# A change to a kernel

A Trainium2 kernel in raw Bass. Each change is traced through the code before it is run; then its result is given, and at the end why.

## The inputs

From the reference program:

~~~python
kernel_name = 'mk_lm_tower_d1_tok_ids768_r4_e3adf7'
~~~

The reference program's inputs, by name, type and shape:

~~~text
x: int32 [32, 128]
itok_BS_0_4999: int32 [32, 128]
mask_BS_i0_1: int32 [32, 128]
pos_BS: int32 [32, 128]
L0_tok_word_table: float32 [30522, 192]
L0_tok_domain_table: float32 [1250, 128]
L0_tok_pos_table: float32 [128, 192]
L0_tok_type_table: float32 [2, 192]
L0_tok_proj_w: float32 [192, 128]
L0_tok_proj_b: float32 [192]
L0_tok_ln_gamma: float32 [192]
L0_tok_ln_beta: float32 [192]
L0_attn_Wqr: float32 [192, 192]
L0_attn_Wqi: float32 [192, 192]
L0_attn_Wkr: float32 [192, 192]
L0_attn_Wki: float32 [192, 192]
L0_attn_Wv: float32 [192, 192]
L0_ffn_ln1_w: float32 [192]
L0_ffn_ln1_b: float32 [192]
L0_ffn_ln2_w: float32 [192]
L0_ffn_ln2_b: float32 [192]
L0_ffn_attn_qkv_w: float32 [192, 576]
L0_ffn_attn_qkv_b: float32 [576]
L0_ffn_attn_proj_w: float32 [192, 192]
L0_ffn_attn_proj_b: float32 [192]
L0_ffn_w_g: float32 [192, 8]
L0_ffn_exp_fc_w: float32 [8, 192, 768]
L0_ffn_exp_fc_b: float32 [8, 1, 768]
L0_ffn_exp_proj_w: float32 [8, 768, 192]
L0_ffn_exp_proj_b: float32 [8, 1, 192]
~~~

## The kernel

This version passes the check below. Parts that the changes do not touch are left out, as marked.

~~~python
from contextlib import ExitStack
import concourse.bass as bass
from concourse import mybir
F32 = mybir.dt.float32
F32R = mybir.dt.float32r
BF16 = mybir.dt.bfloat16
I32 = mybir.dt.int32
U32 = mybir.dt.uint32
ALU = mybir.AluOpType
ACT = mybir.ActivationFunctionType
AX = mybir.AxisListType
SEQS, SEQ, HID = 32, 128, 192
REST = HID - 128
TOKENS = SEQS * SEQ
HEADS, HEAD_DIM = 12, 16
GROUP = 4
GROUPS = SEQS // GROUP
BLOCKS = 3
JOBS = GROUP * BLOCKS
EXPERTS, TOPK, FF = 8, 2, 768
FF_CHUNKS = FF // 128
CAP = (TOPK * 5 * TOKENS) // (4 * EXPERTS)
CAP += CAP % 2
SLOTS = EXPERTS * CAP
# ... lines 25 to 27 left out
WORD_EPS, LN_EPS = 1e-12, 1e-5
STEPS = 16
RING = 3
SCORE_SLOT = {"mag": 2, "cau": 3}
EXP_SLOT = 4
MAG_PROJ = (3, 7, 12, 12, 13, 13, 14, 14, 15)
MAG_VALUE = (9, 14)
CAU_PROJ = (2, 4, 6, 8, 10, 12)
CAU_VALUE = (5, 8, 11, 14)
def back_fills(at):
    fills = [("probT", at)] if 0 <= at < JOBS else []
    return fills + [("ctx", s) for s in range(GROUP) if at == 3 * s + 5]
def magnitude_fills(at):
    fills = back_fills(at - STEPS)
    fills += [("proj", k) for k in range(9) if at == MAG_PROJ[k] - STEPS]
    fills += [("value", k) for k in range(2) if at == MAG_VALUE[k] - STEPS]
    fills += [("domT", 0), ("domT", 1)] if at == 1 - 2 * STEPS else []
# ... lines 45 to 58 stand in the diff
FIRST_PASS, LAST_PASS = -2, 2 * GROUPS + 1
PASSES = range(FIRST_PASS, LAST_PASS + 1)
def group_of(p, away):
    g = p + away
    return g if 0 <= g < 2 * GROUPS else None
def fills_of(p, slot):
    some = []
    for away in (-1, -2, 0, 1, 2):
# ... lines 67 to 73 stand in the diff
    for _slot in range(STEPS):
        for _g, _f in fills_of(_p, _slot):
            PLACE[_g, _f] = (len(PLACE) % RING, len(PLACE) // RING)
FILLS = len(PLACE)
class Phase:
    def __init__(self, sem, name, values_per_fill):
        self.values_per_fill = values_per_fill
        self.high_done = sem(f"{name}_high_done")
        self.scores_full = sem(f"{name}_scores_full")
        self.scores_free = sem(f"{name}_scores_free")
        self.max_done = sem(f"{name}_max_done")
# ... lines 85 to 90 left out
        self.step = {}
        self.sem, self.name = sem, name
    def named(self, what):
        if what not in self.step:
            self.step[what] = self.sem(f"{self.name}_{what}")
        return self.step[what]
def tower_kernel(nc, ids, kinds, word_table, domain_table, pos_table, kind_rows, domain_w, mag_qk, mag_v,
                 causal_qk, causal_qk_b, causal_v, ln_cols, rows, out_w, gate_w, fc_w, fc_b, pj_w, pj_b, out):
    ctx = ExitStack()
    with ctx:
        def sb(name, shape, dt=F32):
            return ctx.enter_context(nc.sbuf_tensor(name, shape, dt))
        def pb(name, shape):
            return ctx.enter_context(nc.psum_tensor(name, shape, F32))
        def sem(name):
            return ctx.enter_context(nc.semaphore(name))
        token_in = nc.dram_tensor("token_in", [TOKENS, 256 + TOPK], F32, kind="Internal").ap()
# ... lines 108 to 110 left out
        resid = sb("resid", [128, SEQS, HID])
        xin = sb("xin", [128, SEQS, HID])
        logits = sb("logits", [128, SEQS, EXPERTS])
# ... lines 114 to 136 left out
        id_all = sb("id_all", [128, 3, SEQS], I32)
        id_now = sb("id_now", [128, 3, GROUP], I32)
        work = sb("work", [128, 4096])
        kind_f = xin[:, :, :].rearrange("p t d -> p (t d)")[0:3, 0:TOKENS]
# ... lines 141 to 151 left out
            k_of = [early(f"k{u}", [128, BLOCKS, GROUP, 2, 128]) for u in range(2)]
        low_hot_at = sb("low_hot", [128, BLOCKS * GROUP * 128], F32R)
        high_hot_at = sb("high_hot", [128, BLOCKS * GROUP * 128], F32R)
        fc_hi = sb("fc_hi", [128, 2, 2, FF], F32R)
        fc_lo = sb("fc_lo", [128, 2, 2, FF], F32R)
        vals_of = [vals[:, :, :, :], work[:, 2560:4096].rearrange("p (s h d) -> p s h d", s=GROUP, h=HEADS)]
        stats = sb("stats", [128, GROUP, 6])
        moments = sb("moments", [128, GROUP, 2])
        rstd = sb("rstd", [128, 6, GROUP])
        o_w = sb("o_w", [128, 2, HID])
        g_w = sb("g_w", [128, 2, EXPERTS])
# ... lines 163 to 174 stand in the diff
        one_f = sb("one_f", [128, TOPK * SEQS])
        token_no = work[:, 1472:1536]
        scratch = work[:, 0:1536].rearrange("p (a n) -> p a n", n=256)
        best = scratch[:, 0, :].rearrange("p (t e) -> p t e", e=8)
        best_at = scratch[:, 1, :].bitcast(U32).rearrange("p (t e) -> p t e", e=8)
        choice = sb("choice", [128, TOPK, SEQS])
        hot = scratch[:, 2, :].bitcast(BF16).rearrange("p (t e) -> p t e", e=EXPERTS)
        rank_e = work[:, 768:1280].rearrange("p (t e) -> p t e", e=EXPERTS)
        rank = sb("rank", [128, TOPK, SEQS])
        keep = sb("keep", [128, TOPK, SEQS])
        slot_f = work[:, 1280:1472].rearrange("p (a n) -> p a n", a=3)
# ... lines 186 to 188 left out
        PAIRS_AT_ONCE, HOT_RING = 4, 3
# ... lines 190 to 203 left out
        weight = sb("weight", [128, SEQS, TOPK])
        gap = sb("gap", [128, 3, SEQS])
        fc_bias = sb("fc_bias", [128, EXPERTS, FF_CHUNKS])
        mag = Phase(sem, "mag", 2)
        cau = Phase(sem, "cau", 1)
        phase_of = lambda n: (mag, n) if n < GROUPS else (cau, n - GROUPS)
        ring_full = [sem(f"ring_full{i}") for i in range(RING)]
        ring_free = [sem(f"ring_free{i}") for i in range(RING)]
# ... lines 212 to 298 left out
        def _(sp):
            def load(dst, src, done=const_loaded):
                sp.dma_start(dst, src).then_inc(done, 16)
# ... lines 302 to 336 left out
            sp.wait_ge(cau.pv_done, JOBS * GROUPS + 2)
# ... lines 338 to 351 left out
            for i in range(OUT_RING):
                sp.wait_ge(y_stored[i], 16 * EXPERTS * CAP_TILES // OUT_RING)
            sp.wait_ge(resid_stored, 16 * GROUPS)
        @blk.gpsimd
        def _(pool):
# ... lines 357 to 379 left out
            def power(n, src, dst, eps, p, name):
                k = p.named(name + "_eps")
                gp.tensor_scalar(dst, src, eps, None, ALU.add).then_inc(k, 1)
                pool.wait_ge(k, n + 1)
                gp.tensor_tensor(dst, dst, half[:, 0:dst.shape[1]], ALU.pow).then_inc(p.named(name), 1)
# ... lines 385 to 430 left out
            def move_rows():
                pool.wait_ge(map_ready, 1)
                slots_at_hand(0, slot_src, 0, 0, src_copied)
                pool.wait_ge(rows_stored, 2 * 16 * GROUPS)
# ... lines 435 to 438 left out
                pool.wait_ge(resid_stored, 16 * GROUPS)
# ... lines 440 to 458 left out
                with pool.Fori(1, EXPERTS // 2 - 1, 1) as r:
                    expert(r * 2, 0, True)
                    expert(r * 2 + 1, 1, True)
                expert(EXPERTS - 2, 0, True)
                expert(EXPERTS - 1, 1, False)
            def layer_norm_scales(g):
                n = g
                pool.wait_ge(cau.named("moments"), n + 1)
                power(n, moments[:, :, 1], rstd[:, 0, :], LN_EPS, cau, "first_rstd")
                k = cau.named("second_var")
                pool.wait_ge(cau.named("first_rstd"), n + 1)
                gp.tensor_tensor(rstd[:, 2, :], moments[:, :, 1], rstd[:, 0, :], ALU.mult).then_inc(k, 1)
                pool.wait_ge(k, 2 * n + 1)
                gp.tensor_tensor(rstd[:, 3, :], rstd[:, 2, :], rstd[:, 0, :], ALU.mult).then_inc(k, 1)
                pool.wait_ge(k, 2 * n + 2)
                power(n, rstd[:, 3, :], rstd[:, 1, :], LN_EPS, cau, "second_rstd")
# ... lines 475 to 481 stand in the diff
                                 ).then_inc(cau.named("resid_added"), 1)
                pool.wait_ge(cau.named("resid_added"), n + 1)
                pool.wait_ge(z_ready, n + 1)
                gp.tensor_copy(xin[:, n, :], z[:, s % 2, :]).then_inc(z_kept, 1)
            def one_pass(p):
                ready, before, coming, fetched = (group_of(p, away) for away in (-1, -2, 2, 3))
# ... lines 488 to 497 stand in the diff
                        layer_norm_scales(coming - GROUPS)
                    if fetched is not None and fetched < GROUPS:
                        gather_step(fetched, slot)
            for p in range(FIRST_PASS - 1, LAST_PASS + 1):
                one_pass(p)
            pool.wait_ge(cau.pv_done, JOBS * GROUPS + 2)
            gp.iota(number, pattern=[[1, 128]], base=0, channel_multiplier=0,
                    allow_small_or_imprecise_dtypes=True)
            gp.iota(token_no, pattern=[[0, TOPK], [128, SEQS]], base=1, channel_multiplier=1,
                    allow_small_or_imprecise_dtypes=True)
            gp.iota(spare_row[:, :], pattern=[[0, EXPERTS], [128, CAP_TILES]], base=TOKENS + 1, channel_multiplier=1,
# ... lines 509 to 511 left out
        def _(pe):
            for i in range(RING):
                pe.sem_inc(ring_free[i], 1)
            for p in (mag, cau):
# ... lines 516 to 518 left out
            def transpose(dst, src, n=128):
                return pe.transpose(dst, src, ident[0:n, 0:n])
            def split_product(dst, x, w_cols, v, begun=None):
                pairs = ((x[0], w_cols[0]), (x[0], w_cols[1]), (x[1], w_cols[0]), (x[2], w_cols[2]),
                         (x[2], w_cols[3]))
                for k, (a, w) in enumerate(pairs):
                    lhs, rhs = (a, w) if v else (w, a)
                    last = pe.matmul(dst, lhs, rhs, start=(k == 0), stop=(k == 4))
                    if begun is not None and k == 0:
                        last.then_inc(begun, 1)
                return last
            def taken_out(n, *fills):
                last = {}
                for f in fills:
                    i, use = PLACE[n, f]
                    last[i] = max(last.get(i, 0), use)
                for i, use in last.items():
                    pe.wait_ge(ring_free[i], use + 2)
            def fill(number, f):
                p, g = phase_of(number)
                i, n = PLACE[number, f]
                kind, s = f
                pe.wait_ge(ring_free[i], n + 1)
                dst = ps_ring[:, i, :]
                if kind == "xT":
                    pe.wait_ge(p.x_ready, GROUP * g + 2 * s + 2)
                    for t in range(2):
                        for c in range(2):
                            last = transpose(dst[:, 256 * t + 128 * c:256 * t + 128 * c + 128],
                                             xn[:, 2 * s + t, 128 * c:128 * c + 128])
                elif kind == "proj":
                    m, b = divmod(s, 3)
                    if s == 0:
                        taken_out(number, ("xT", 0), ("xT", 1))
                        if p is cau and g == 0:
                            pe.wait_ge(cau_w_split, 2)
                    col = slice(128 * b, 128 * b + 128)
                    last = split_product(dst, (x_hi[:, 0, :], x_lo[:, :], x_hi[:, 1, :]),
                                         (w_hi[:, 0, m, col], w_lo[:, 0, m, col], w_hi[:, 1, m, col],
                                          w_lo[:, 1, m, col]), False)
                elif kind == "value":
                    for t in range(p.values_per_fill):
                        k = 128 * (p.values_per_fill * s + t)
                        tok = slice(k, k + 128)
                        last = split_product(dst[:, HID * t:HID * t + HID],
                                             (x_hi[:, 0, tok], x_lo[:, tok], x_hi[:, 1, tok]),
                                             (v_hi[:, 0, :], v_lo[:, 0, :], v_hi[:, 1, :], v_lo[:, 1, :]), True)
                elif kind == "domT":
                    pe.wait_ge(dom_got, 16 * GROUP * (g + 1))
                    for t in range(2):
                        last = transpose(dst[:, 128 * t:128 * t + 128], got_dom[:, 2 * s + t, :])
                elif kind == "embed":
                    taken_out(number, ("domT", s))
                    pe.wait_ge(p.named("kinds_done"), 1)
                    for t in (2 * s, 2 * s + 1):
                        o = HID * (t % 2)
                        k = 128 * (GROUP * g + t)
                        pe.matmul(dst[:, o:o + HID], dom_t[:, t, :], dom_w[:, :], start=True, stop=False)
                        last = pe.matmul(dst[:, o:o + HID], kind_f[:, k:k + 128], kind_w[:, :],
                                         start=False, stop=True)
                elif kind == "ctxT":
                    pe.wait_ge(p.named("ctx_dup"), GROUP * g + s + 1)
                    transpose(dst[:, 0:128], ctx_n[:, 0:128])
                    last = transpose(dst[:, 128:256], ctx_n[:, 128:256])
                elif kind == "out":
                    taken_out(number, ("ctxT", s))
                    pe.matmul(dst[:, 0:HID], ctxn_t[:, 0, :], o_w[:, 0, :], start=True, stop=False)
                    last = pe.matmul(dst[:, 0:HID], ctxn_t[0:REST, 1, :], o_w[0:REST, 1, :],
                                     start=False, stop=True)
                elif kind == "zT":
                    pe.wait_ge(z_ready, GROUP * g + s + 1)
# ... lines 590 to 603 stand in the diff
                        last = transpose(dst[:, 128 * h:128 * h + 128], probs[:, s, h, :])
                elif kind == "ctx":
                    pe.wait_ge(p.ctx_copied, GROUP * g + s + 2)
                    for b in range(BLOCKS):
                        last = transpose(dst[:, 128 * b:128 * b + 128], ctx_t[:, b, :])
                last.then_inc(ring_full[i], 1)
            def scores(number, j):
                p, g = phase_of(number)
                q, k = q_of[number % 2], k_of[number % 2]
                s, b = divmod(j, 3)
                if j == 0:
                    taken_out(number, *[("proj", n) for n in range(9 if p is mag else 6)])
                for pair in range(2):
                    pe.wait_ge(p.scores_free, 2 * (JOBS * g + j) + pair + 1)
                    if p is cau and g == 0 and j == 0:
                        pe.wait_ge(mag.scores_free, 2 * JOBS * GROUPS + 2)
                    for h in (2 * pair, 2 * pair + 1):
                        r = slice(32 * h, 32 * h + 32)
                        if p is mag:
# ... lines 623 to 628 left out
            def values_product(number, j):
                p, g = phase_of(number)
                s, b = divmod(j, 3)
                i, n = PLACE[number, ("probT", j)]
                pe.wait_ge(ring_free[i], n + 2)
                if b == 0:
                    pe.wait_ge(p.ctx_copied, GROUP * g + s + 1)
                for h in range(4):
                    last = pe.matmul(ps_ctx[32 * h:32 * h + 32, 128 * b:128 * b + 128],
                                     vals_of[number % 2][:, s, 4 * b + h, :], prob_t[:, j % 2, h, :],
                                     start=True, stop=True, skip_group_check=True)
                last.then_inc(p.pv_done, 1)
            def one_pass(p):
                now, ready = group_of(p, 0), group_of(p, -1)
                for slot in range(STEPS):
                    fills = fills_of(p, slot)
                    if ready is not None and slot < JOBS:
                        fill(*fills.pop(0))
                    if now is not None and 0 <= slot - SCORE_SLOT[phase_of(now)[0].name] < JOBS:
                        scores(now, slot - SCORE_SLOT[phase_of(now)[0].name])
                    if ready is not None and 1 <= slot <= JOBS:
                        values_product(ready, slot - 1)
                    for n, f in fills:
# ... lines 652 to 663 left out
            for q in range(chunks):
                pe.wait_ge(hots_made, q + 1)
                k, at = divmod(q, chunks // TOPK)
# ... lines 667 to 678 left out
            def turn_x(e, c):
                t0, nt = CHUNKS[c]
                pe.wait_ge(x_loaded[c], e * (16 * nt) + 16 * nt)
                for m in range(t0 // 2, (t0 + nt) // 2):
                    i, n = turn_place(e, m)
                    pe.wait_ge(ex_turn_free[i], n + 1)
                    for t in (2 * m, 2 * m + 1):
                        for part in range(2):
                            at = 256 * (t % 2) + 128 * part
# ... lines 688 to 690 left out
            def first_layer(u, e, c):
# ... lines 692 to 697 left out
                tok = slice(0, 128 * nt)
                for f_ in range(FF_CHUNKS):
                    i = f_ % FC_RING
                    pe.wait_ge(gelu_done[i], e * 6 + 2 * c + f_ // FC_RING + 1)
                    col = slice(128 * f_, 128 * f_ + 128)
                    split_product(ps_scores[:, i, tok], (x_hi[:, 0, tok], x_lo[:, tok], x_hi[:, 1, tok]),
# ... lines 704 to 706 left out
            def second_layer(r, u, e, c):
# ... lines 708 to 712 left out
                for t in range(t0, t0 + nt):
                    i, n = y_place(e, t)
                    pe.wait_ge(y_free[i], n + 1)
                    tok = slice(128 * (t - t0), 128 * (t - t0) + 128)
                    for f_ in range(FF_CHUNKS):
                        last = pe.matmul(ps_y[i][:, 0:HID], hidden[:, c % 2, f_, tok], pj_w_sb[:, u, f_, :],
# ... lines 719 to 733 left out
            with pe.Fori(0, EXPERTS // 2 - 1, 1) as r:
                expert(r, 0, True)
                expert(r, 1, True)
            expert(EXPERTS // 2 - 1, 0, True)
            expert(EXPERTS // 2 - 1, 1, False)
        @blk.scalar
        def _(act):
            sc = nc.scalar
            def split_weights_high(loaded, done, m):
                act.wait_ge(loaded, 6 * 16)
                raw_qk, raw_v = raw_weights(m)
                sc.activation(w_hi[:, :, 0:m, :], raw_qk, ACT.Copy).then_inc(done, 1)
                sc.activation(v_hi[:, :, :], raw_v, ACT.Copy).then_inc(done, 1)
            def fill(number, f):
                p, g = phase_of(number)
# ... lines 749 to 755 stand in the diff
                tok = slice(128 * s, 128 * s + 128)
                if kind == "xT":
                    two = slice(256 * s, 256 * s + 256)
                    by_chunk = src.rearrange("p (s c t) -> p c s t", s=2, c=2)
                    if p is mag:
                        sc.activation(x_hi[:, :, two].rearrange("p c (s t) -> p c s t", s=2), by_chunk,
                                      ACT.Copy).then_inc(p.high_done, 1)
                    else:
                        if s > 0:
                            fi, fn = PLACE[number, ("xT", s - 1)]
                            act.wait_ge(ring_free[fi], fn + 2)
                        for c in range(2):
                            last = sc.activation(x_full[:, c, :].rearrange("p (s t) -> p s t", s=2),
                                                 by_chunk[:, c, :, :], ACT.Identity, bias=ln_c[:, 2 + c:3 + c],
                                                 scale=ln_c[:, c:c + 1])
                        last.then_inc(p.high_done, 1)
                elif kind == "proj":
                    m, b = divmod(s, 3)
                    q, k = q_of[number % 2], k_of[number % 2]
                    view = src.rearrange("p (s k) -> p s k", s=GROUP)
                    if p is mag:
                        sc.activation(q[:, b, :, :] if m == 0 else k[:, b, :, m - 1, :], view, ACT.Copy
                                      ).then_inc(ring_free[i], 1)
                    else:
                        if g >= 2:
                            act.wait_ge(cau.scores_full, 2 * JOBS * (g - 1))
                        sc.activation(q[:, b, :, :] if m == 0 else k[:, b, :, 0, :], view, ACT.Identity,
                                      bias=qk_b[:, s:s + 1]).then_inc(ring_free[i], 1)
                elif kind == "value":
                    if g >= 2:
                        act.wait_ge(mag.pv_done, JOBS * (g - 2) + 3 * (2 * s + 1) + 3 + 2)
                    sc.activation(vals_of[number % 2][:, 2 * s:2 * s + 2, :, 0:HEAD_DIM],
                                  src[:, 0:2 * HID].rearrange("p (s h d) -> p s h d", s=2, h=HEADS),
                                  ACT.Copy).then_inc(ring_free[i], 1)
                elif kind == "domT":
                    sc.activation(dom_t[:, 2 * s:2 * s + 2, :], src[:, 0:256].rearrange("p (s t) -> p s t", s=2),
                                  ACT.Copy).then_inc(ring_free[i], 1)
                elif kind == "ctxT":
                    sc.activation(ctxn_t, src[:, 0:256].rearrange("p (c t) -> p c t", c=2),
                                  ACT.Copy).then_inc(ring_free[i], 1)
                elif kind == "zT":
                    sc.activation(z_t[:, 0, tok], src[:, 0:128], ACT.Identity, bias=ln_c[:, 6:7],
# ... lines 798 to 806 stand in the diff
                                  ACT.Exp if p is mag else ACT.Copy).then_inc(ring_free[i], 1)
            def squares(g, j):
                act.wait_ge(mag.max_done, JOBS * g + j + 1)
                for pair in range(2):
                    act.wait_ge(mag.scores_full, 2 * (JOBS * g + j) + pair + 1)
                    h = slice(2 * pair, 2 * pair + 2)
                    sc.activation(square[:, j % 2, h, :, :].rearrange("p h m k -> p h (m k)"),
                                  ps_scores[:, h, 0:256], ACT.Square).then_inc(mag.scores_free, 1)
            def roots(g, s):
                act.wait_ge(mag.max_done, JOBS * g + 3 * s + 3 + 2)
                sc.activation(row_root[:, s, :], row_max[:, s, :], ACT.Sqrt, scale=1.0 / HEAD_DIM
                              ).then_inc(mag.named("max_root_done"), 1)
                for j in range(3 * s, 3 * s + 3):
                    sc.activation(probs[:, j, :, :], probs[:, j, :, :], ACT.Sqrt, scale=1.0 / HEAD_DIM
                                  ).then_inc(mag.named("root_done"), 1)
            def causal_exponentials(g, j):
                s, b = divmod(j, 3)
                act.wait_ge(cau.scores_free, 2 * (JOBS * g + j) + 2 + 2)
                for h in range(4):
                    last = sc.activation(probs[:, j, h, :], probs[:, j, h, :], ACT.Exp,
                                         bias=neg_max[:, s, 4 * b + h:4 * b + h + 1], scale=-1.0)
                last.then_inc(cau.shifted, 1)
            def copy_ctx(p, gb, s):
                act.wait_ge(p.pv_done, JOBS * gb + 3 * s + 3 + 2)
                sc.activation(ctx_t[:, :, :], ps_ctx[:, 0:384].rearrange("p (b q) -> p b q", b=3),
                              ACT.Copy).then_inc(p.ctx_copied, 1)
            def one_pass(p):
                now, ready = group_of(p, 0), group_of(p, -1)
                for slot in range(STEPS):
                    fills = fills_of(p, slot)
                    if ready is not None and slot < JOBS:
                        fill(*fills.pop(0))
                    if now is not None and now < GROUPS and 0 <= slot - SCORE_SLOT["mag"] < JOBS:
                        squares(now, slot - SCORE_SLOT["mag"])
                    if now is not None and now < GROUPS and slot >= 12:
                        roots(now, slot - 12)
                    if now is not None and now >= GROUPS and 0 <= slot - EXP_SLOT < JOBS:
                        causal_exponentials(now - GROUPS, slot - EXP_SLOT)
                    for n, f in fills:
                        fill(n, f)
                    if ready is not None and slot >= 3 and slot % 3 == 0 and slot // 3 <= GROUP:
                        copy_ctx(*phase_of(ready), slot // 3 - 1)
                if p == GROUPS - 2:
                    for f in (("proj", 8), ("value", 1)):
                        i, n = PLACE[GROUPS - 1, f]
# ... lines 852 to 858 left out
            sc.activation(gap[:, 1, :], gap[:, 0, :], ACT.Exp).then_inc(gap_exp, 1)
            for q in range(TOPK * SEQS // PAIRS_AT_ONCE):
                act.wait_ge(ones_made, q + 1)
                for j in range(PAIRS_AT_ONCE):
                    c = PAIRS_AT_ONCE * q + j
                    last = sc.activation(high_hot[:, q % HOT_RING, j, :], high_one[:, q % HOT_RING, j, :], ACT.Copy,
                                         scale=token_no[:, c:c + 1])
                last.then_inc(hots_made, 1)
            def expert_weights_high(e, u):
                act.wait_ge(raw_loaded, 48 * e + 48)
                apart(act)
                sc.activation(fc_hi[:, u, :, :], raw_fc, ACT.Copy).then_inc(fc_high, 1)
# ... lines 871 to 904 left out
            act.wait_ge(bias_loaded, 16 * (1 + EXPERTS))
# ... lines 906 to 913 left out
        def _(dve):
# ... lines 915 to 927 left out
            def fill(number, fl):
                p, g = phase_of(number)
                i, n = PLACE[number, fl]
                kind, s = fl
                src = ps_ring[:, i, :]
                free = ring_free[i]
                two = slice(256 * s, 256 * s + 256)
                hl = slice(REST, 128)
                if kind == "xT":
                    dve.wait_ge(p.high_done, 2 * g + s + 1)
                    if p is mag:
# ... lines 939 to 942 left out
                        ve.tensor_tensor(halves(x_hi[hl, 1, two]), by_chunk[hl, 1, :, :],
                                         halves(f(x_hi[hl, 1, two])), ALU.subtract).then_inc(free, 1)
                    else:
# ... lines 946 to 948 left out
                        ve.tensor_tensor(x_hi[hl, 1, two], x_full[hl, 1, :], f(x_hi[hl, 1, two]),
                                         ALU.subtract).then_inc(free, 1)
                elif kind == "proj" and p is mag and s in DVE_PROJ:
                    dve.wait_ge(ring_full[i], n + 1)
                    m, b = divmod(s, 3)
                    q, k = q_of[number % 2], k_of[number % 2]
                    ve.tensor_copy(q[:, b, :, :] if m == 0 else k[:, b, :, m - 1, :],
                                   src.rearrange("p (s k) -> p s k", s=GROUP)).then_inc(free, 1)
                elif kind == "value" and p is cau:
                    dve.wait_ge(ring_full[i], n + 1)
                    old, old_g = phase_of(number - 2)
                    dve.wait_ge(old.pv_done, JOBS * old_g + 3 * s + 3 + 2)
                    ve.tensor_tensor(vals_of[number % 2][:, s, :, 0:HEAD_DIM],
                                     src[:, 0:HID].rearrange("p (h d) -> p h d", h=HEADS),
                                     row_c[:, 2, :].rearrange("p (h d) -> p h d", h=HEADS),
                                     ALU.add).then_inc(free, 1)
                elif kind == "embed":
                    dve.wait_ge(ring_full[i], n + 1)
                    pair = got_word[:, 2 * s:2 * s + 2, :]
                    ve.tensor_tensor(pair, src[:, 0:2 * HID].rearrange("p (s d) -> p s d", s=2), pair,
                                     ALU.add).then_inc(free, 1)
                elif kind == "ctx":
                    t = GROUP * g + s
                    dve.wait_ge(ring_full[i], n + 1)
                    v = src[:, 0:384].rearrange("p (h x) -> p h x", x=32)
                    ve.reciprocal(recip[:, :], v[:, :, HEAD_DIM]).then_inc(p.recip_done, 1)
                    dve.wait_ge(p.recip_done, t + 1)
                    ve.tensor_tensor(ctx_n[:, 0:HID].rearrange("p (h d) -> p h d", h=HEADS), v[:, :, 0:HEAD_DIM],
                                     recip[:, :].unsqueeze(2).to_broadcast([128, HEADS, HEAD_DIM]),
                                     ALU.mult).then_inc(free, 1)
                    dve.wait_ge(free, n + 2)
                    if p is mag:
                        ve.tensor_tensor(resid[:, t, :], resid[:, t, :], ctx_n[:, 0:HID], ALU.add
                                         ).then_inc(p.ctx_done, 1)
                    else:
                        ve.tensor_copy(ctx_n[:, HID:256], ctx_n[:, 128:HID]).then_inc(p.named("ctx_dup"), 1)
                elif kind == "out":
                    t = GROUP * g + s
                    dve.wait_ge(ring_full[i], n + 1)
                    ve.tensor_tensor(out_b, src[:, 0:HID], row_c[:, 3, :], ALU.add).then_inc(free, 1)
                    dve.wait_ge(free, n + 2)
                    ve.tensor_tensor(xin[:, t, :], xin[:, t, :], out_b, ALU.add
                                     ).then_inc(p.named("layer_sum"), 1)
# ... lines 992 to 1010 stand in the diff
                s, b = divmod(j, 3)
                if number > 0:
                    i, n = PLACE[number - 1, ("probT", j)]
                    dve.wait_ge(ring_full[i], n + 1)
                for pair in range(2):
                    if p is mag:
                        dve.wait_ge(mag.scores_free, 2 * (JOBS * g + j) + pair + 1 + 2)
                    else:
                        dve.wait_ge(cau.scores_full, 2 * (JOBS * g + j) + pair + 1)
                    for h in (2 * pair, 2 * pair + 1):
                        if p is mag:
                            last = ve.tensor_tensor_reduce(out=probs[:, j, h, :], in0=square[:, j % 2, h, 0, :],
                                                           in1=square[:, j % 2, h, 1, :], scale=1.0,
                                                           scalar=-3.0e38, op0=ALU.add, op1=ALU.max,
                                                           accum_out=row_max[:, s, 4 * b + h:4 * b + h + 1])
                        else:
                            last = ve.tensor_tensor_reduce(out=probs[:, j, h, :], in0=ps_scores[:, h, 0:128],
                                                           in1=causal[:, :], scale=-(HEAD_DIM ** -0.5),
                                                           scalar=3.0e38, op0=ALU.add, op1=ALU.min,
                                                           accum_out=neg_max[:, s, 4 * b + h:4 * b + h + 1])
                    if p is cau:
                        last.then_inc(cau.scores_free, 1)
                if p is mag:
# ... lines 1034 to 1049 left out
            def group_moments(p, src, g, name):
                for s in range(GROUP):
                    last = ve.bn_stats(stats[:, s, :], src(s))
                last.then_inc(p.named(name + "_stats"), 1)
                dve.wait_ge(p.named(name + "_stats"), g + 1)
                for s in range(GROUP):
                    last = ve.bn_aggr(moments[:, s, :], stats[:, s, :])
                last.then_inc(p.named(name), 1)
            def scale_tile(dst, src, s, r):
                return ve.tensor_scalar(dst, src, moments[:, s, 0:1], rstd[:, r, s:s + 1], ALU.subtract, ALU.mult)
            def dup_view(a):
                return a.unsqueeze(1).to_broadcast([128, 2, REST])
            def embedding_step(g, slot):
# ... lines 1063 to 1065 left out
                elif slot == 4:
                    i, n = PLACE[g, ("embed", 1)]
                    dve.wait_ge(ring_free[i], n + 2)
# ... lines 1069 to 1075 left out
                elif slot in (7, 8):
                    i_row, op, src = ((0, ALU.mult, got_word[:, :, :]), (1, ALU.add, tiles))[slot - 7]
# ... lines 1078 to 1083 left out
                elif slot in (12, 13):
# ... lines 1085 to 1093 left out
            def x_free(number):
                if number > 0:
                    i, n = PLACE[number - 1, ("xT", 1)]
                    dve.wait_ge(ring_full[i], n + 1)
            def causal_input_step(g, slot):
                stats_done, in_done = cau.named("moments_stats"), cau.named("x_in")
# ... lines 1100 to 1105 left out
                elif slot == 4:
                    dve.wait_ge(stats_done, 2 * g + 2)
                    for s in range(GROUP):
                        last = ve.bn_aggr(moments[:, s, :], stats[:, s, :])
                    last.then_inc(cau.named("moments"), 1)
                elif slot in (7, 8):
                    if slot == 7:
                        dve.wait_ge(cau.named("moments"), g + 1)
                        dve.wait_ge(cau.named("first_rstd"), g + 1)
                    for s in (2 * (slot - 7), 2 * (slot - 7) + 1):
                        last = scale_tile(xin[:, GROUP * g + s, :], resid[:, GROUP * g + s, :], s, 0)
                    last.then_inc(in_done, 1)
                elif slot in (10, 11):
                    if slot == 10:
                        dve.wait_ge(in_done, 2 * g + 2)
                        dve.wait_ge(cau.named("second_rstd"), g + 1)
                        x_free(GROUPS + g)
                    for s in (2 * (slot - 10), 2 * (slot - 10) + 1):
                        t = GROUP * g + s
                        r = rstd[:, 1, s:s + 1]
                        ve.tensor_scalar(xn[:, s, 0:128], xin[:, t, 0:128], r, None, ALU.mult)
                        ve.tensor_scalar(xn[:, s, 128:256].rearrange("p (c d) -> p c d", c=2),
                                         dup_view(xin[:, t, 128:HID]), r, None, ALU.mult).then_inc(cau.x_ready, 1)
            count = [0]
            def step(ins):
# ... lines 1131 to 1150 stand in the diff
                        fill(n, fl)
                    if now is not None and now < GROUPS and slot >= 13:
                        for j in range(3 * (slot - 13), 3 * (slot - 13) + 3):
                            shift_rows(now, j)
# ... lines 1155 to 1162 stand in the diff
                        causal_input_step(coming - GROUPS, slot)
                if p == GROUPS - 2:
                    split_weights_low(cau_w_loaded, cau_w_high, cau_w_split, 2)
# ... lines 1166 to 1172 stand in the diff
                pairs = TOPK * SEQS
                dve.wait_ge(number_made, 1)
                ve.tensor_tensor(hot[:, :, :], number[:, 0:EXPERTS].unsqueeze(1).to_broadcast([128, pairs, EXPERTS]),
                                 chosen.unsqueeze(2).to_broadcast([128, pairs, EXPERTS]),
                                 ALU.is_equal).then_inc(hot_ready, 1)
                dve.wait_ge(gap_exp, 1)
                step(ve.tensor_scalar(gap[:, 2, :], gap[:, 1, :], 1.0, None, ALU.add))
                step(ve.reciprocal(weight[:, :, 0], gap[:, 2, :]))
                ve.tensor_tensor(weight[:, :, 1], gap[:, 1, :], weight[:, :, 0], ALU.mult).then_inc(weights_made, 1)
                dve.wait_ge(ranked, 1)
                dve.wait_ge(hot_ready, 1)
                total = ps_scores[:, 1, :].rearrange("p (t e) -> p t e", e=EXPERTS)
                for e in range(EXPERTS):
                    last = ve.tensor_tensor_scan(rank_e[:, :, e], one_f[:, :], total[:, :, e], 0.0,
                                                 ALU.mult, ALU.add)
                step(last)
                step(ve.tensor_tensor(rank_e[:, :, :], rank_e[:, :, :], total, ALU.subtract))
                step(ve.tensor_tensor(rank_e[:, :, :], rank_e[:, :, :],
                                      ps_scores[:, 0, :].rearrange("p (t e) -> p t e", e=EXPERTS), ALU.add))
                step(ve.tensor_tensor(rank_e[:, :, :], rank_e[:, :, :], hot[:, :, :], ALU.mult))
                ranks = rank[:, :, :].rearrange("p k t -> p (k t)")
                keeps = keep[:, :, :].rearrange("p k t -> p (k t)")
                step(ve.tensor_reduce(ranks, rank_e[:, :, :], AX.X, ALU.add))
                step(ve.tensor_scalar(keeps, ranks, float(CAP), None, ALU.is_lt))
                step(ve.tensor_scalar(slot_f[:, 0, :], keeps, -float(SLOTS), float(SLOTS), ALU.mult, ALU.add))
                step(ve.tensor_tensor(slot_f[:, 0, :], slot_f[:, 0, :], ranks, ALU.add))
                step(ve.scalar_tensor_tensor(out=slot_f[:, 0, :], in0=chosen, scalar=float(CAP),
                                             in1=slot_f[:, 0, :], op0=ALU.mult, op1=ALU.add))
                low_i, high_i, low, high = at_i[:, 0, :], at_i[:, 1, :], at_f[:, 0, :], at_f[:, 1, :]
                step(ve.tensor_copy(at_i[:, 2, :], slot_f[:, 0, :]))
                step(ve.tensor_scalar(low_i, at_i[:, 2, :], LOW - 1, None, ALU.bitwise_and))
                step(ve.tensor_scalar(high_i, at_i[:, 2, :], LOW.bit_length() - 1, None, ALU.logical_shift_right))
                step(ve.tensor_copy(low, low_i))
                step(ve.tensor_copy(high, high_i))
                for q in range(pairs // PAIRS_AT_ONCE):
                    if q >= HOT_RING:
                        dve.wait_ge(hots_used, q - HOT_RING + 1)
                    some = slice(PAIRS_AT_ONCE * q, PAIRS_AT_ONCE * (q + 1))
                    ve.tensor_tensor(low_hot[:, q % HOT_RING, :, :],
                                     number.unsqueeze(1).to_broadcast([128, PAIRS_AT_ONCE, LOW]),
                                     low[:, some].unsqueeze(2).to_broadcast([128, PAIRS_AT_ONCE, LOW]), ALU.is_equal)
                    ve.tensor_tensor(high_one[:, q % HOT_RING, :, :],
                                     number[:, 0:HIGH].unsqueeze(1).to_broadcast([128, PAIRS_AT_ONCE, HIGH]),
                                     high[:, some].unsqueeze(2).to_broadcast([128, PAIRS_AT_ONCE, HIGH]),
# ... lines 1217 to 1219 left out
                step(ve.tensor_copy(second, ps_scores[:, 3, 0:HIGH]))
                step(ve.tensor_tensor(token, second, ps_scores[:, 2, 0:HIGH], ALU.add))
# ... lines 1222 to 1227 left out
            def experts():
                dve.wait_ge(bias_loaded, 16 * (1 + EXPERTS))
# ... lines 1230 to 1234 left out
                def take_weights(e, u, c):
                    t0, nt = CHUNKS[c]
                    dve.wait_ge(x_loaded[c], e * (16 * nt) + 16 * nt)
                    first, second = slot_x[c][:, :, 256], slot_x[c][:, :, 257]
                    new, second_here = row_w[:, 0, 0:nt], slot_second[:, bass.ds(e * CAP_TILES + t0, nt)]
                    ve.tensor_tensor(new, second, first, ALU.subtract).then_inc(slot_w_step, 1)
# ... lines 1241 to 1245 left out
                    ve.tensor_tensor(slot_w[:, u, t0:t0 + nt], new, first, ALU.add).then_inc(slot_w_made, 1)
                def split_x(e, u, c):
# ... lines 1248 to 1250 left out
                    for m in range(t0 // 2, (t0 + nt) // 2):
                        tok = slice(128 * (2 * m - t0), 128 * (2 * m - t0) + 256)
                        dve.wait_ge(ex_whole, e * (CAP_TILES // 2) + m + 1)
                        ve.tensor_copy(x_hi[:, :, tok], x_full[:, :, :]).then_inc(ex_high, 1)
# ... lines 1255 to 1308 left out
def kernel(**inputs):
# ... lines 1310 to 1313 left out
    tok, attn, ffn = "L0_tok_", "L0_attn_", "L0_ffn_"
# ... lines 1315 to 1356 left out
~~~

## The check

Each version is built for the chip and then run in the instruction-level simulator with its race detector on. The run must end, and the outputs must be finite and agree with the reference within bounds. A version can fail by a data race, a semaphore race, a deadlock, NaN or inf, wrong values, a read of memory that it has not written, or a refusal by the build. The simulator fills memory that was never written with NaN and refuses most reads of bytes that still belong to an earlier tile. The race detector takes semaphore waits and drains, with what follows from them, as order. Queue order serves between TensorE's matmuls and transposes, except in the row-tile case below; on another engine it does not order a compute instruction's write after an earlier compute instruction's read, whatever the distance. It also counts as data races, when nothing orders them, two engines on one PSUM bank and 32-partition quadrant, reads included; two matmuls from different row tiles of one tiling mode into one bank and quadrant; and two Pool instructions in which different Q7 cores both read or both write the same 16 partitions, the cores being counted from each operand's start partition. A wait on an engine's compute instruction covers its earlier compute instructions. Most reads of SBUF or PSUM bytes last written under another tensor's name are refused, padding included.

## Change 1, to the kernel above

~~~diff
--- before.py
+++ after.py
@@ -45,14 +45,16 @@
     fills += [("embed", 0)] if at == 2 - 2 * STEPS else []
     fills += [("embed", 1)] if at == 3 - 2 * STEPS else []
     return fills + [("xT", k) for k in range(2) if at == k - STEPS]
-def causal_fills(at):
+LAGS = {"ctxT": 6, "out": 7, "scale": 8, "norm": 9, "zT": 10, "keep": 10, "logits": 11}
+LAST_LAGS = {"ctxT": 7, "out": 9, "scale": 10, "norm": 12, "zT": 13, "keep": 13, "logits": 15}
+def due(number, what, at):
+    k = at - (LAST_LAGS if number == 2 * GROUPS - 1 else LAGS)[what]
+    return k // 3 if k % 3 == 0 and 0 <= k // 3 < GROUP else None
+def causal_fills(number, at):
     fills = back_fills(at - STEPS)
-    for s in range(GROUP):
-        fills += [("ctxT", s)] if at == STEPS + 3 * s + 6 else []
-        fills += [("out", s)] if at == STEPS + 3 * s + 7 else []
-        fills += [("zT", s)] if at == STEPS + 3 * s + 10 else []
-    fills += [("logits", 0)] if at == 2 * STEPS + 4 else []
-    fills += [("logitsT", 0)] if at == 2 * STEPS + 5 else []
+    for what in ("ctxT", "out", "zT", "logits"):
+        s = due(number, what, at - STEPS)
+        fills += [(what, s)] if s is not None else []
     fills += [("proj", k) for k in range(6) if at == CAU_PROJ[k] - STEPS]
     fills += [("value", k) for k in range(4) if at == CAU_VALUE[k] - STEPS]
     return fills + [("xT", k) for k in range(2) if at == k - STEPS]
@@ -67,7 +69,7 @@
         g = group_of(p, away)
         if g is not None:
             at = STEPS * (p - g) + slot
-            some += [(g, f) for f in (magnitude_fills if g < GROUPS else causal_fills)(at)]
+            some += [(g, f) for f in (magnitude_fills(at) if g < GROUPS else causal_fills(g, at))]
     return some
 PLACE = {}
 for _p in PASSES:
@@ -163,12 +165,11 @@
         z = sb("z", [128, 2, HID])
         z_t = sb("z_t", [128, 2, GROUP * 128])
         dom_t = z_t[:, 0, :].rearrange("p (s t) -> p s t", s=GROUP)
-        gate_t = work[0:EXPERTS, 1536:2048]
         ctxn_t = work[:, 2048:2304].rearrange("p (c t) -> p c t", c=2)
         out_b = work[:, 2304:2304 + HID]
         x_full = sb("x_full", [128, 2, 256])
         z_stats = sb("z_stats", [128, 6])
-        z_moments = sb("z_moments", [128, 2])
+        z_moments = sb("z_moments", [128, 2, 2])
         number = work[:, 3840:3968]
         below = sb("below", [128, 128], BF16)
         ones_b = sb("ones_b", [128, 128], BF16)
@@ -475,7 +476,7 @@
             def z_scale(g, s):
                 n = GROUP * g + s
                 pool.wait_ge(cau.named("z_moments"), n + 1)
-                power(n, z_moments[:, 1:2], rstd[:, 4, 0:1], LN_EPS, cau, "z_rstd")
+                power(n, z_moments[:, s % 2, 1:2], rstd[:, 4 + s % 2, 0:1], LN_EPS, cau, "z_rstd")
             def keep_z(g, s):
                 n = GROUP * g + s
                 gp.tensor_tensor(resid[:, n, :], resid[:, n, :], xin[:, n, :], ALU.add
@@ -488,10 +489,10 @@
                 for slot in range(STEPS):
                     for n, at in ((ready, slot), (before, slot + STEPS)):
                         if n is not None and n >= GROUPS:
-                            if at >= 8 and (at - 8) % 3 == 0 and (at - 8) // 3 < GROUP:
-                                z_scale(n - GROUPS, (at - 8) // 3)
-                            if at >= 10 and (at - 10) % 3 == 0 and (at - 10) // 3 < GROUP:
-                                keep_z(n - GROUPS, (at - 10) // 3)
+                            if due(n, "scale", at) is not None:
+                                z_scale(n - GROUPS, due(n, "scale", at))
+                            if due(n, "keep", at) is not None:
+                                keep_z(n - GROUPS, due(n, "keep", at))
                     if coming is not None and coming < GROUPS:
                         embedding_norm(coming, slot)
                     elif coming is not None and slot == 6:
@@ -590,14 +591,11 @@
                     transpose(dst[:, 0:128], z[:, s % 2, 0:128])
                     last = transpose(dst[0:REST, 128:256], z[:, s % 2, 128:HID])
                 elif kind == "logits":
-                    taken_out(number, ("zT", GROUP - 1))
-                    pe.matmul(dst[0:EXPERTS, :], g_w[:, 0, :], z_t[:, 0, :], start=True, stop=False)
-                    last = pe.matmul(dst[0:EXPERTS, :], g_w[0:REST, 1, :], z_t[0:REST, 1, :],
+                    taken_out(number, ("zT", s))
+                    tok = slice(128 * s, 128 * s + 128)
+                    pe.matmul(dst[:, 0:EXPERTS], z_t[:, 0, tok], g_w[:, 0, :], start=True, stop=False)
+                    last = pe.matmul(dst[:, 0:EXPERTS], z_t[0:REST, 1, tok], g_w[0:REST, 1, :],
                                      start=False, stop=True)
-                elif kind == "logitsT":
-                    taken_out(number, ("logits", s))
-                    for t in range(GROUP):
-                        last = transpose(dst[:, 8 * t:8 * t + 8], gate_t[:, 128 * t:128 * t + 128], EXPERTS)
                 elif kind == "probT":
                     pe.wait_ge(p.shifted, JOBS * g + s + 1)
                     for h in range(4):
@@ -749,7 +747,7 @@
                 i, n = PLACE[number, f]
                 kind, s = f
                 src = ps_ring[:, i, :]
-                if kind in ("embed", "out", "logitsT", "ctx") or (kind == "value" and p is cau) or (
+                if kind in ("embed", "out", "logits", "ctx") or (kind == "value" and p is cau) or (
                         kind == "proj" and p is mag and s in DVE_PROJ):
                     return
                 act.wait_ge(ring_full[i], n + 1)
@@ -798,9 +796,6 @@
                                   scale=ln_c[:, 4:5]).then_inc(z_used, 1)
                     sc.activation(z_t[0:REST, 1, tok], src[0:REST, 128:256], ACT.Identity,
                                   bias=ln_c[0:REST, 7:8], scale=ln_c[0:REST, 5:6]).then_inc(ring_free[i], 1)
-                elif kind == "logits":
-                    sc.activation(gate_t, src[0:EXPERTS, :],
-                                  ACT.Copy).then_inc(ring_free[i], 1)
                 elif kind == "probT":
                     act.wait_ge(p.pv_done, JOBS * g + s + 1)
                     sc.activation(prob_t[:, s % 2, :, :], src.rearrange("p (h q) -> p h q", h=4),
@@ -992,19 +987,22 @@
                     dve.wait_ge(p.named("layer_sum"), t + 1)
                     ve.bn_stats(z_stats[:, :], xin[:, t, :]).then_inc(p.named("z_stats"), 1)
                     dve.wait_ge(p.named("z_stats"), t + 1)
-                    ve.bn_aggr(z_moments[:, :], z_stats[:, :]).then_inc(p.named("z_moments"), 1)
-                elif kind == "logitsT":
+                    ve.bn_aggr(z_moments[:, s % 2, :], z_stats[:, :]).then_inc(p.named("z_moments"), 1)
+                elif kind == "logits":
+                    t = GROUP * g + s
                     dve.wait_ge(ring_full[i], n + 1)
-                    ve.tensor_copy(logits[:, GROUP * g:GROUP * g + GROUP, :],
-                                   src[:, 0:GROUP * EXPERTS].rearrange("p (t e) -> p t e", t=GROUP)
-                                   ).then_inc(free, 1)
+                    ve.tensor_copy(logits[:, t, :], src[:, 0:EXPERTS]).then_inc(free, 1)
+                    dve.wait_ge(free, n + 2)
+                    ve.max(best[:, t, :], logits[:, t, :]).then_inc(p.named("best"), 1)
+                    dve.wait_ge(p.named("best"), t + 1)
+                    ve.max_index(best_at[:, t, :], best[:, t, :], logits[:, t, :]).then_inc(p.named("ordered"), 1)
             def normalise_z(p, gb, s):
                 t = GROUP * gb + s
                 dve.wait_ge(p.named("z_rstd"), t + 1)
                 dve.wait_ge(p.named("z_moments"), t + 1)
                 dve.wait_ge(z_used, t + 1)
                 dve.wait_ge(z_kept, t + 1)
-                ve.tensor_scalar(z[:, s % 2, :], xin[:, t, :], z_moments[:, 0:1], rstd[:, 4, 0:1],
+                ve.tensor_scalar(z[:, s % 2, :], xin[:, t, :], z_moments[:, s % 2, 0:1], rstd[:, 4 + s % 2, 0:1],
                                  ALU.subtract, ALU.mult).then_inc(z_ready, 1)
             def maxima(number, j):
                 p, g = phase_of(number)
@@ -1131,20 +1129,9 @@
                 count[0] += 1
                 ins.then_inc(route, 1)
                 dve.wait_ge(route, count[0])
-            def order_experts(first, end):
-                for t in range(first, end):
-                    last = ve.max(best[:, t, :], logits[:, t, :])
-                step(last)
-                for t in range(first, end):
-                    last = ve.max_index(best_at[:, t, :], best[:, t, :], logits[:, t, :])
-                step(last)
             def one_pass(p):
                 now, ready, coming, before = (group_of(p, away) for away in (0, -1, 2, -2))
                 for slot in range(STEPS):
-                    if p == LAST_PASS - 1 and slot == 6:
-                        i, n = PLACE[2 * GROUPS - 2, ("logitsT", 0)]
-                        dve.wait_ge(ring_free[i], n + 2)
-                        order_experts(0, SEQS - GROUP)
                     if now is not None and 0 <= slot - SCORE_SLOT[phase_of(now)[0].name] < JOBS:
                         maxima(now, slot - SCORE_SLOT[phase_of(now)[0].name])
                     for n, fl in fills_of(p, slot):
@@ -1155,8 +1142,8 @@
                     if ready is not None and ready < GROUPS and 2 <= slot < 5:
                         shift_rows(ready, slot + 7)
                     for n, at in ((ready, slot), (before, slot + STEPS)):
-                        if n is not None and n >= GROUPS and at >= 9 and (at - 9) % 3 == 0 and (at - 9) // 3 < GROUP:
-                            normalise_z(cau, n - GROUPS, (at - 9) // 3)
+                        if n is not None and n >= GROUPS and due(n, "norm", at) is not None:
+                            normalise_z(cau, n - GROUPS, due(n, "norm", at))
                     if coming is not None and coming < GROUPS:
                         embedding_step(coming, slot)
                     elif coming is not None:
@@ -1166,7 +1153,7 @@
             def route_tokens():
                 for i in range(RING):
                     dve.wait_ge(ring_free[i], (FILLS - i - 1) // RING + 1 + 1)
-                order_experts(SEQS - GROUP, SEQS)
+                dve.wait_ge(cau.named("ordered"), SEQS)
                 ve.tensor_tensor(gap[:, 0, :], best[:, :, 1], best[:, :, 0], ALU.subtract).then_inc(gap_ready, 1)
                 step(ve.tensor_copy(choice[:, :, :], best_at[:, :, 0:TOPK].rearrange("p t k -> p k t")))
                 chosen = choice[:, :, :].rearrange("p k t -> p (k t)")
~~~

### Trace

1. The hunks in order.
 - `LAGS`, `LAST_LAGS`, `due`, `causal_fills(number, at)`: the causal schedule. One `logits` fill per tile replaces one `logits` and one `logitsT` per group, and the last group gets longer lags.
 - `fills_of`: passes `g` along, so `PLACE` and `FILLS` change.
 - Buffers: `gate_t` (work 1536:2048) goes; `z_moments` becomes [128, 2, 2].
 - `z_scale`: uses `z_moments[:, s % 2, 1:2]` and rstd row 4 + s%2.
 - Pool `one_pass`: takes its slots from `due`.
 - PE `logits`: tokens are now the output partitions, `dst[:, 0:8]`; `logitsT` goes.
 - ACT: skips `logits`, and its gate copy goes.
 - DVE: `bn_aggr` into the parity half. The `logits` fill copies, then runs `max` and `max_index`, with semaphores `best` and `ordered`.
 - `normalise_z`: parity indices.
 - `order_experts` and its two calls go; `route_tokens` waits on `ordered`.

2. Schedule arithmetic. In `due`, k = -3 gives k//3 = -1, which is rejected, and s = 0 is tested with `is not None`. A normal group has ctxT at 6, 9, 12, 15; out at 7, 10, 13, 16; zT at 10, 13, 16, 19; logits at 11, 14, 17, 20. The last group (number 2*GROUPS-1) has ctxT 7..16, out 9..18, zT 13..22, logits 15..24. The largest, 24, is pass g+2, slot 8. LAST_PASS = 2*GROUPS+1 is that group's g+2, so every fill is issued. Pool and DVE use at = slot or slot+16, the same numbers as `at - STEPS` in the fills. Nothing is dropped.

3. Does `fills.pop(0)` still take probT? `fills_of` starts with away -1, and `causal_fills` starts with `back_fills`, whose first entry is probT for 0..11. Yes.

4. Can the ring deadlock? A fill at use n waits for `ring_free[i] >= n+1`, from the consumer of the fill three places back. At slot 11 of a causal ready group PE issues probT(11), ctx(2), logits(0), plus others. ACT consumes probT before its exponentials. DVE runs `maxima` first, which needs scores that PE issues at that slot before the non-probT fills. Consumers follow the order of `PLACE`. The additions inside the DVE `logits` fill wait only on DVE's own increments. `taken_out(number, ("zT", s))` waits for an ACT fill one slot earlier (two in the last group). No cycle follows.

5. New matmul. `z_t[:, 0, tok]` is [128,128] stationary and `g_w[:, 0, :]` is [128,8] moving; the second product has K = 64 on both sides, both starting at partition 0. Output is 128 partitions by 8 fp32 in one bank, start then stop, the same form as `out`. The z_t bytes come from ACT's two zT activations; the second increments ring_free, which `taken_out` waits for at use+2, and a wait on an engine's compute instruction covers its earlier compute instructions. The next group's zT activation rewrites tile s only after `ring_full` of a PE fill later than the logits matmuls. The result equals the old product and transpose apart from rounding.

6. DVE `logits` fill. It waits `ring_full >= n+1` and copies to `logits[:, t, :]`. The wait `free >= n+2` (1 initial, n earlier, 1 own) closes copy to max. `best >= t+1` closes max to max_index. Both counts rise once per tile in order t = 0..31, so `ordered >= 32` covers all of both arrays before `gap` and `choice` read them. The next PE writer of the bank waits n+2 as well, so no bank conflict arises on evacuation.

7. Does the longer life of `best` (work 0:256) and `best_at` (work 256:512) meet another user? They used to be written from pass 2*GROUPS, slot 6; now the first write is pass GROUPS+1, slot 11. Visible causal users of work are ctxn_t 2048:2304, out_b 2304:2496 and vals 2560:4096. Route data at 512:1536 comes after the passes, though Pool's `token_no` at 1472:1536 comes after pv_done; neither reaches 0:512. The definitions of xn, square and prob_t are left out, so this cannot be settled fully; no printed line shows a conflict. The magnitude users end with the last magnitude pass and would be ordered by the score and ring waits before pass GROUPS+1.

8. Last group, moments. out(0) is at 9, scale(0) at 10, out(1) at 12 and norm(0) at 12, after the DVE fills. So bn_aggr(1) precedes norm(0). Does it overwrite tile 0's mean? It writes half 1, while norm(0) reads half 0. bn_aggr(2), at slot 15, writes half 0 after norm(0). Are DVE's own read and that write ordered? out(2) contains `dve.wait_ge(free, n + 2)` on a DVE instruction later than norm(0), which covers it. Pool's read of half 0 is covered by norm(0)'s wait on `z_rstd >= t+1`.

9. `z_stats` is still single. In the last group bn_stats(1) follows bn_aggr(0) with no norm between them. Is the overwrite ordered? out(1) waits for `free >= n+2` and then `layer_sum >= t+1`, both from DVE instructions issued after bn_aggr(0). That closes it without the norm.

10. rstd row 4 + s%2. Pool writes tile n's row after `z_moments >= n+1`. That bn_aggr comes on DVE after norm(n-2): slots 15 and 12 in the last group, out(s+2) at 3s+13 against norm at 3s+9 otherwise. The read is complete. Row 5 lies inside the [128, 6, GROUP] tensor, and `layer_norm_scales` uses rows 0 to 3. Any embedding use of row 5 would have coming < GROUPS, long before.

11. z, xin and Pool order. Last group: norm(s) at 12+3s, zT and keep at 13+3s, norm(s+1) at 15+3s, so whether `z_used` and `z_kept` start at 1 or 2 (left out) the waits can be met. At 13+3s Pool does scale(s+1), then keep(s); out(s+1) on DVE at 12+3s does not need keep(s). Keep's first read of xin follows layer_sum through the z_moments wait, and its overwrite waits for z_ready.

12. ctx path in the last group. ctx_n of s is transposed at 3s+7 and rewritten at 3s+8, after `ring_full` of a later PE fill. ctxn_t is rewritten by ACT for s+1 at 3s+10, after PE's ctxT(s+1), which follows out(s) at 3s+9. The Trainium skill's page on TensorE states that matmuls start and complete in program order, so that ring_full covers the earlier read.

13. Removed parts. `order_experts` made four `step` increments of `route`; `count` is local and the printed waits on `route` use it. `logitsT` has no other printed reference. The `FILLS` formula in `route_tokens` follows the new count. Two semaphores are added; the total cannot be formed.

14. Weighing. No printed line gives a certain fault. The riskiest access is bn_aggr of the last group running before the previous tile's norm; the parity index `z_moments[:, s % 2, :]` closes it, with `dve.wait_ge(free, n + 2)` two tiles on. The residual doubt is the early write into work 0:512 beside unprinted views, a possible race. The forecast is that the version passes.

Verdict before the run: it passes the check (chance of passing: 82 in 100).

### Result

The version passed the check. It also gave the right result on a Trainium2 chip.

## Why change 1 passed

A near version failed with a data race:

~~~text
RaceCondition: Single-core race (core 0)
WRITE(z_moments) without proper synchronization with prior op READ(z_moments) which is Pool instruction #317, but this WRITE is only synchronized with Pool instructions through #314.
Prior Instruction I-940 :  PL TensorScalarPtr wait:S[cau_z_moments]>=29 out=[dt.float32@rstd_set+16:[[24, 128], [1, 1]]] in=[dt.float32@z_moments_set+1:[[2, 128], [1, 1]], 0.00001] op0=AluOpType.add reverse0=False op1=AluOpType.bypass reverse1=False apply_transpose=False is_tensor_scalar_addr=False is_scalar_tensor_tensor=False is_tensor_tensor_scan=False negate_second_output=False  update:S[cau_z_rstd_eps]++1
[cut]
~~~

From that version to this one:

~~~diff
--- before.py
+++ after.py
@@ -170,5 +170,5 @@
         x_full = sb("x_full", [128, 2, 256])
         z_stats = sb("z_stats", [128, 6])
-        z_moments = sb("z_moments", [128, 2])
+        z_moments = sb("z_moments", [128, 2, 2])
         number = work[:, 3840:3968]
         below = sb("below", [128, 128], BF16)
@@ -477,5 +477,5 @@
                 n = GROUP * g + s
                 pool.wait_ge(cau.named("z_moments"), n + 1)
-                power(n, z_moments[:, 1:2], rstd[:, 4, 0:1], LN_EPS, cau, "z_rstd")
+                power(n, z_moments[:, s % 2, 1:2], rstd[:, 4 + s % 2, 0:1], LN_EPS, cau, "z_rstd")
             def keep_z(g, s):
                 n = GROUP * g + s
@@ -988,5 +988,5 @@
                     ve.bn_stats(z_stats[:, :], xin[:, t, :]).then_inc(p.named("z_stats"), 1)
                     dve.wait_ge(p.named("z_stats"), t + 1)
-                    ve.bn_aggr(z_moments[:, :], z_stats[:, :]).then_inc(p.named("z_moments"), 1)
+                    ve.bn_aggr(z_moments[:, s % 2, :], z_stats[:, :]).then_inc(p.named("z_moments"), 1)
                 elif kind == "logits":
                     t = GROUP * g + s
@@ -1003,5 +1003,5 @@
                 dve.wait_ge(z_used, t + 1)
                 dve.wait_ge(z_kept, t + 1)
-                ve.tensor_scalar(z[:, s % 2, :], xin[:, t, :], z_moments[:, 0:1], rstd[:, 4, 0:1],
+                ve.tensor_scalar(z[:, s % 2, :], xin[:, t, :], z_moments[:, s % 2, 0:1], rstd[:, 4 + s % 2, 0:1],
                                  ALU.subtract, ALU.mult).then_inc(z_ready, 1)
             def maxima(number, j):
~~~

The place where this could most easily have broken is the last group's `LAST_LAGS`. There `out` has lag 9 and `norm` lag 12, so `out` of tile 1 and `norm` of tile 0 both fall at 12. In the DVE's `one_pass`, `fill(n, fl)` comes before `normalise_z`, so tile 1's `bn_aggr` is issued before tile 0's `normalise_z`, and so before its wait on `z_rstd`.

The line that keeps this right is `z_moments[:, s % 2, :]`, with matching parity in `z_scale` and `normalise_z`. Tile 1 writes the other half. Tile 2 writes tile 0's half at 15, after `normalise_z` has waited for `z_rstd` at `t + 1`. `rstd[:, 4 + s % 2, 0:1]` separates the scales in the same way.

The near version had one `z_moments`. Its message names the Pool read with `wait:S[cau_z_moments]>=29`, which is n = 28, tile 0 of the last group. The write is known to follow Pool only through #314, short of #317. The message does not print the writer, which is likely tile 1's `bn_aggr`. By the same DVE order, tile 0's `normalise_z` would also have read tile 1's mean (not run).

In the kernel before the change, and in the near version's groups under `LAGS`, `norm` at 9 precedes the next `out` at 10, so the `z_rstd` wait protected the single buffer. The deciding rule, that a cross-engine overwrite needs a wait covering the read, comes from the check and the message.

The trace in hindsight. The forecast was right. Steps 8 to 10 decided it: `bn_aggr` of tile 1 runs ahead of `norm` of tile 0, the parity half takes the write, and the `z_rstd` wait covers Pool's read before tile 2 reuses the half. The near version's message confirms that this was the live risk. 

Step 7 rested on left-out definitions of xn, square and prob_t, step 10 on the unprinted `embedding_norm` for rstd row 5, step 11 on the left-out starting values of `z_used` and `z_kept`, and step 13 on a semaphore total that is not printed. The result settles all four for this version, including the earlier writes to `best` and `best_at` in work 0:512.

To carry over. When a schedule change lets one engine produce the next tile's statistics before it has consumed the previous tile's, recheck every single buffer whose overwrite was ordered only by that consumer's wait, in the group with the special lags too.
